# A change to a kernel

A Trainium2 kernel in Tile. Each change is traced through the code before it is run; then its result is given, and at the end why.

## The inputs

From the reference program:

~~~python
kernel_name = 'mk_xattn_ffn_d2_seqx_r4_760c85'
~~~

The reference program's inputs, by name, type and shape:

~~~text
x: float32 [16, 256, 256]
ctx_1024: float32 [16, 256, 256]
L0_xattn_Wq: float32 [256, 256]
L0_xattn_Wkv: float32 [32, 256]
L0_xattn_Wc: float32 [256, 256]
L0_ffn_Wr: float32 [8, 256]
L0_ffn_W1: float32 [8, 256, 1024]
L0_ffn_b1: float32 [8, 1024]
L0_ffn_W2: float32 [8, 1024, 256]
L0_ffn_b2: float32 [8, 256]
L1_xattn_ln_gamma: float32 [256]
L1_xattn_ln_beta: float32 [256]
L1_xattn_w_q: float32 [256, 1024]
L1_xattn_w_kv: float32 [256, 2048]
L1_xattn_w_out: float32 [1024, 256]
L1_xattn_b_out: float32 [256]
L1_xattn_gate: float32 [1]
L1_ffn_Wc: float32 [256, 32, 4]
L1_ffn_bc: float32 [32, 4]
L1_ffn_W1: float32 [32, 4, 256, 32]
L1_ffn_b1: float32 [32, 4, 32]
L1_ffn_W2: float32 [32, 4, 256, 32]
L1_ffn_b2: float32 [32, 4, 256]
~~~

## The kernel

This version passes the check below. Parts that the changes do not touch are left out, as marked.

~~~python
from contextlib import ExitStack
import concourse.bass as bass
import concourse.tile as tile
from concourse import mybir
from concourse.bass import ts
from concourse.masks import make_identity
F32 = mybir.dt.float32
AF = mybir.ActivationFunctionType
ALU = mybir.AluOpType
AX = mybir.AxisListType
PSUM = bass.MemoryType.PSUM
P = 128
B, S, D = 16, 256, 256
NT = B * S // P
DC = D // P
EPS = 1e-5
H = 16
DH0 = 16
DH1 = 64
INNER = H * DH1
KVW = 2 * P + DH0
E0 = 8
HID = 1024
HC = HID // P
TG = 512
NG = B * S // TG
G = 32
NE, SETS, F = 32, 4, 32
ES = NE * SETS
QT = 8
QG = QT * P // G
class Net:
    def __init__(self, ctx, tc, a):
# ... lines 34 to 36 left out
        self.cst = ctx.enter_context(tc.tile_pool(name="cst", bufs=1))
        self.ident = self.cst.tile([P, P], F32, name="ident")
        make_identity(nc, self.ident)
        self.rev = self.cst.tile([P, S], F32, name="rev")
        nc.gpsimd.iota(
            self.rev, pattern=[[-1, S]], base=S, channel_multiplier=0,
            allow_small_or_imprecise_dtypes=True,
        )
        self.eps = self.cst.tile([P, 1], F32, name="eps")
        nc.gpsimd.memset(self.eps, EPS)
        self.x = []
        for b in range(B):
            t = self.cst.tile([P, 2, D], F32, name=f"x_{b}")
            self.x.append(t)
    def xt(self, i):
        return self.x[i // 2][:, i % 2, :]
    def psum_pools(self, ctx, name):
        tc = self.tc
        self.ps_lg = ctx.enter_context(tc.tile_pool(name=f"{name}_lg", bufs=2, space=PSUM))
        self.ps_tr = ctx.enter_context(tc.tile_pool(name=f"{name}_tr", bufs=2, space=PSUM))
        self.ps_mm = ctx.enter_context(tc.tile_pool(name=f"{name}_mm", bufs=2, space=PSUM))
    def evac(self, out, in_, scale=None):
        nc = self.nc
        self.flip ^= 1
        if self.flip:
            if scale is None:
                nc.vector.tensor_copy(out, in_)
            else:
                nc.vector.tensor_scalar(out, in_, scale, None, ALU.mult)
        else:
            nc.scalar.activation(out, in_, AF.Copy, scale=1.0 if scale is None else scale)
    def stats_tiles(self, pool, name):
        mv = pool.tile([P, NT, 2], F32, name=f"{name}_mv")
        rs = pool.tile([P, NT], F32, name=f"{name}_rs")
        return mv, rs
    def stats(self, pool, src, mv, i):
        nc = self.nc
        st = pool.tile([P, 6], F32, tag="bnst", name="bnst", bufs=4)
        nc.vector.bn_stats(st, src)
        nc.vector.bn_aggr(mv[:, i, :], st)
    def rstd(self, mv, rs, i0, i1):
        nc = self.nc
        nc.scalar.activation(rs[:, i0:i1], mv[:, i0:i1, 1], AF.Sqrt, bias=self.eps)
        nc.vector.reciprocal(rs[:, i0:i1], rs[:, i0:i1])
    def normed(self, out, src, mv, rs, i):
        self.nc.vector.tensor_scalar(
            out, src, mv[:, i, 0:1], rs[:, i : i + 1], ALU.subtract, ALU.mult
        )
    def attention(self, work, small, q, k, v, dh, pos, o):
        nc = self.nc
        for lt in range(2):
            for hg in range(H // 4):
                lg = self.ps_lg.tile([P, 4, S], F32, tag="lg", name="lg")
# ... lines 90 to 92 left out
                nmx = small.tile([P, 4], F32, tag="nmx", name="nmx")
                nc.vector.tensor_reduce(nmx, lg, AX.X, ALU.max, negate=True)
                ex = work.tile([P, 4, S], F32, tag="ex", name="ex")
                den = small.tile([P, 4], F32, tag="den", name="den")
# ... lines 97 to 102 left out
                rden = small.tile([P, 4], F32, tag="rden", name="rden")
                nc.vector.reciprocal(rden, den)
                exT = work.tile([P, 2, 4, P], F32, tag="exT", name="exT")
                for mc in range(2):
                    tr = self.ps_tr.tile([P, 4, P], F32, tag="tr", name="tr")
# ... lines 108 to 110 left out
                ov = self.ps_mm.tile([P, 4, dh], F32, tag="mm", name="ov")
# ... lines 112 to 118 left out
                nc.vector.tensor_tensor(
                    o[:, lt, ts(hg, 4), :], ov,
                    rden.unsqueeze(2).to_broadcast([P, 4, dh]), ALU.mult,
                )
    def layer0_attention(self, mv1):
        nc, tc, a = self.nc, self.tc, self.a
        with ExitStack() as ctx:
            self.psum_pools(ctx, "a")
            wp = ctx.enter_context(tc.tile_pool(name="a_w", bufs=1))
            work = ctx.enter_context(tc.tile_pool(name="a_work", bufs=3))
            big = ctx.enter_context(tc.tile_pool(name="a_big", bufs=2))
            small = ctx.enter_context(tc.tile_pool(name="a_small", bufs=6))
# ... lines 131 to 135 left out
            wq = wp.tile([P, DC, D], F32, name="wq")
            nc.gpsimd.dma_start(wq, a["L0_WqT"].rearrange("(c p) e -> p c e", p=P))
            wc = wp.tile([P, DC, D], F32, name="wc")
            nc.gpsimd.dma_start(wc, a["L0_WcT"].rearrange("(c p) e -> p c e", p=P))
            wkv = wp.tile([P, DC, 2 * DH0], F32, name="wkv")
            nc.gpsimd.dma_start(wkv, a["L0_WkvT"].rearrange("(c p) e -> p c e", p=P))
            wkp = wp.tile([P, DC, KVW], F32, name="wkp")
# ... lines 143 to 157 left out
            for b in range(B):
                xb, ctxT = self.x[b], self.ctxT[b]
                xn = work.tile([P, 2, D], F32, tag="xn", name="xn")
                for t in range(2):
                    self.normed(xn[:, t, :], xb[:, t, :], mv, rs, 2 * b + t)
                xnT = work.tile([P, DC, S], F32, tag="xnT", name="xnT")
                tr = self.ps_tr.tile([P, DC, 2, P], F32, tag="tr", name="tr")
# ... lines 165 to 168 left out
                qT = big.tile([P, DC, S], F32, tag="qT", name="qT")
                mm = self.ps_mm.tile([P, DC, S], F32, tag="mm", name="mm")
# ... lines 171 to 177 left out
                kvp = big.tile([P, 2, KVW], F32, tag="kvp", name="kvp")
                for mc in range(2):
                    mm = self.ps_mm.tile([P, KVW], F32, tag="mm", name="mm")
# ... lines 181 to 186 left out
                sc = self.ps_mm.tile([P, 2, S], F32, tag="mm", name="sc")
# ... lines 188 to 193 left out
                best = small.tile([P, 2], F32, tag="best", name="best")
                nc.vector.tensor_reduce(best, sc, AX.X, ALU.max)
                key = work.tile([P, 2, S], F32, tag="key", name="key")
# ... lines 197 to 201 left out
                first = small.tile([P, 2], F32, tag="first", name="first")
                nc.vector.tensor_reduce(first, key, AX.X, ALU.max)
                hot = work.tile([P, 2, S], F32, tag="hot", name="hot")
# ... lines 205 to 208 left out
                hotT = big.tile([P, 2, S], F32, tag="hotT", name="hotT")
                tr = self.ps_tr.tile([P, 2, 2, P], F32, tag="tr", name="tr")
# ... lines 211 to 214 left out
                kT = big.tile([P, 2, S], F32, tag="kT", name="kT")
                mm = self.ps_mm.tile([P, 2, S], F32, tag="mm", name="mm")
# ... lines 217 to 223 left out
                vv = big.tile([P, 2, DH0], F32, tag="vv", name="vv")
                mm = self.ps_mm.tile([P, 2, DH0], F32, tag="mm", name="mm")
# ... lines 226 to 232 left out
                o = big.tile([P, 2, H, DH0], F32, tag="o", name="o")
# ... lines 234 to 241 left out
                oT = big.tile([P, DC, S], F32, tag="oT", name="oT")
                tr = self.ps_tr.tile([P, DC, 2, P], F32, tag="tr", name="tr")
# ... lines 244 to 248 left out
                mm = self.ps_mm.tile([P, 2, D], F32, tag="mm", name="mm")
                for t in range(2):
                    for c in range(DC):
# ... lines 252 to 254 left out
                        )
                nc.vector.tensor_tensor(xb, xb, mm, ALU.add)
                for t in range(2):
                    self.stats(small, xb[:, t, :], mv1, 2 * b + t)
    def layer0_experts(self, mv1, rs1, mv2):
        nc, tc, a = self.nc, self.tc, self.a
        with ExitStack() as ctx:
            ps_h = ctx.enter_context(tc.tile_pool(name="b_psh", bufs=4, space=PSUM))
            ps_y = ctx.enter_context(tc.tile_pool(name="b_psy", bufs=4, space=PSUM))
            keep = ctx.enter_context(tc.tile_pool(name="b_keep", bufs=1))
            wp = ctx.enter_context(tc.tile_pool(name="b_w", bufs=2))
            hp = ctx.enter_context(tc.tile_pool(name="b_h", bufs=2))
            work = ctx.enter_context(tc.tile_pool(name="b_work", bufs=3))
            small = ctx.enter_context(tc.tile_pool(name="b_small", bufs=4))
            wr = keep.tile([P, DC, E0], F32, name="wr")
            nc.gpsimd.dma_start(wr, a["L0_WrT"].rearrange("(c p) e -> p c e", p=P))
            b1 = keep.tile([P, E0, HC], F32, name="b1")
            nc.gpsimd.dma_start(b1, a["L0_b1T"].rearrange("p (e h) -> p e h", h=HC))
            b2 = keep.tile([E0, D], F32, name="b2")
            nc.gpsimd.dma_start(b2, a["L0_b2"])
            self.rstd(mv1, rs1, 0, NT)
            xnT = []
            rl = keep.tile([P, NT, E0], F32, name="rl")
            for g in range(NG):
                xT = keep.tile([P, DC, TG], F32, name=f"xnT_{g}")
                xnT.append(xT)
                trs = []
                for c in range(DC):
                    tr = ps_h.tile([P, TG // P, P], F32, tag="h", name=f"tr{c}")
                    trs.append(tr)
                for t in range(TG // P):
                    i = g * (TG // P) + t
                    xn = work.tile([P, D], F32, tag="xn", name="xn")
                    self.normed(xn, self.xt(i), mv1, rs1, i)
                    for c in range(DC):
                        nc.tensor.transpose(trs[c][:, t, :], xn[:, ts(c, P)], self.ident)
                for c in range(DC):
                    self.evac(xT[:, c, :], trs[c].rearrange("p t l -> p (t l)"))
                lo = ps_y.tile([P, TG // P, E0], F32, tag="y", name="lo")
                for t in range(TG // P):
                    for c in range(DC):
                        nc.tensor.matmul(
                            lo[:, t, :], xT[:, c, ts(t, P)], wr[:, c, :],
                            start=(c == 0), stop=(c == DC - 1),
                        )
                self.evac(rl[:, ts(g, TG // P), :], lo)
            comb = self.top2(keep, small, rl)
            for b in range(B):
                ct = ps_y.tile([P, 2, P], F32, tag="y", name="ct")
                for t in range(2):
                    nc.tensor.matmul(
                        ct[0:E0, t, :], comb[:, 2 * b + t, :], self.ident, start=True, stop=True
                    )
                cT = small.tile([E0, 2, P], F32, tag="cT", name="cT", bufs=2)
                self.evac(cT, ct[0:E0])
                bb = ps_y.tile([P, 2, D], F32, tag="y", name="bb")
                for t in range(2):
                    nc.tensor.matmul(bb[:, t, :], cT[:, t, :], b2, start=True, stop=True)
                nc.vector.tensor_tensor(self.x[b], self.x[b], bb, ALU.add)
            for e in range(E0):
                w1 = wp.tile([P, DC, HID], F32, tag="w1", name="w1")
                nc.sync.dma_start(w1, a["L0_W1"][e].rearrange("(c p) h -> p c h", p=P))
                w2 = wp.tile([P, HC, D], F32, tag="w2", name="w2")
                nc.sync.dma_start(w2, a["L0_W2"][e].rearrange("(c p) d -> p c d", p=P))
                for g in range(NG):
                    hT = hp.tile([P, HC, TG], F32, tag="hT", name="hT")
                    for hc in range(HC):
                        ph = ps_h.tile([P, TG], F32, tag="h", name="ph")
                        for c in range(DC):
                            nc.tensor.matmul(
                                ph, w1[:, c, ts(hc, P)], xnT[g][:, c, :],
                                start=(c == 0), stop=(c == DC - 1),
                            )
                        nc.scalar.activation(
                            hT[:, hc, :], ph, AF.Gelu, bias=b1[:, e, hc : hc + 1]
                        )
                    for t in range(TG // P):
                        i = g * (TG // P) + t
                        py = ps_y.tile([P, D], F32, tag="y", name="py")
                        for hc in range(HC):
                            nc.tensor.matmul(
                                py, hT[:, hc, ts(t, P)], w2[:, hc, :],
                                start=(hc == 0), stop=(hc == HC - 1),
                            )
                        xi = self.xt(i)
                        nc.vector.scalar_tensor_tensor(
                            xi, py, comb[:, i, e : e + 1], xi, ALU.mult, ALU.add
                        )
                        if e == E0 - 1:
                            self.stats(small, xi, mv2, i)
    def top2(self, keep, small, rl):
        nc = self.nc
        shape = [P, NT, E0]
        rev = self.rev[:, 0:E0].unsqueeze(1).to_broadcast(shape)
        def wide(t):
            return t.unsqueeze(2).to_broadcast(shape)
        def tmp(name):
            return keep.tile([P, NT], F32, name=name)
        mx, sm = tmp("r_mx"), tmp("r_sm")
        nc.vector.tensor_reduce(mx, rl, AX.X, ALU.max)
        pr = keep.tile(shape, F32, name="r_pr")
        nc.vector.tensor_tensor(pr, rl, wide(mx), ALU.subtract)
        nc.scalar.activation(pr, pr, AF.Exp)
        nc.vector.tensor_reduce(sm, pr, AX.X, ALU.add)
        nc.vector.reciprocal(sm, sm)
        nc.vector.tensor_tensor(pr, pr, wide(sm), ALU.mult)
        comb = keep.tile(shape, F32, name="r_comb")
        left = keep.tile(shape, F32, name="r_left")
        hit = keep.tile(shape, F32, name="r_hit")
        top, first = tmp("r_top"), tmp("r_first")
        for n in range(2):
            src = pr if n == 0 else left
            nc.vector.tensor_reduce(top, src, AX.X, ALU.max)
            nc.vector.tensor_tensor(hit, src, wide(top), ALU.is_equal)
            nc.vector.tensor_tensor(hit, hit, rev, ALU.mult)
            nc.vector.tensor_reduce(first, hit, AX.X, ALU.max)
            nc.vector.tensor_tensor(hit, hit, wide(first), ALU.is_equal)
            if n == 0:
                nc.vector.scalar_tensor_tensor(left, hit, -2.0, pr, ALU.mult, ALU.add)
                nc.vector.tensor_tensor(comb, hit, pr, ALU.mult)
            else:
                nc.vector.tensor_tensor(hit, hit, pr, ALU.mult)
                nc.vector.tensor_tensor(comb, comb, hit, ALU.add)
        return comb
    def load_layer1_attention(self, pool):
        nc, a = self.nc, self.a
        self.w_q = pool.tile([P, DC, INNER], F32, name="w_q")
        nc.gpsimd.dma_start(self.w_q, a["L1_w_q"].rearrange("(c p) n -> p c n", p=P))
        self.w_kv = pool.tile([P, DC, 2 * INNER], F32, name="w_kv")
        nc.gpsimd.dma_start(self.w_kv, a["L1_w_kv"].rearrange("(c p) n -> p c n", p=P))
        self.w_out = pool.tile([P, INNER // P, D], F32, name="w_out")
        nc.gpsimd.dma_start(self.w_out, a["L1_w_out"].rearrange("(c p) n -> p c n", p=P))
        self.gamma = pool.tile([P, DC], F32, name="gamma")
        nc.gpsimd.dma_start(self.gamma, a["L1_gammaT"])
        self.beta = pool.tile([P, DC], F32, name="beta")
        nc.gpsimd.dma_start(self.beta, a["L1_betaT"])
        self.b_out = pool.tile([P, D], F32, name="b_out")
        nc.gpsimd.dma_start(self.b_out, a["L1_b_out"].partition_broadcast(P))
        self.gate = pool.tile([P, 1], F32, name="gate")
        nc.gpsimd.dma_start(self.gate, a["L1_gate"].partition_broadcast(P))
    def layer1_attention(self, mv2, mv3):
        nc, tc = self.nc, self.tc
        NC = INNER // P
        with ExitStack() as ctx:
            self.psum_pools(ctx, "c")
            keep = ctx.enter_context(tc.tile_pool(name="c_keep", bufs=1))
            work = ctx.enter_context(tc.tile_pool(name="c_work", bufs=2))
            big = ctx.enter_context(tc.tile_pool(name="c_big", bufs=2))
            one = ctx.enter_context(tc.tile_pool(name="c_one", bufs=1))
            small = ctx.enter_context(tc.tile_pool(name="c_small", bufs=6))
            rs2 = keep.tile([P, NT], F32, name="ln2_rs")
            self.rstd(mv2, rs2, 0, NT)
            mvi, rsi = self.stats_tiles(keep, "ln2i")
            for i in range(NT):
                y = work.tile([P, D], F32, tag="y", name="y")
                self.normed(y, self.xt(i), mv2, rs2, i)
                self.stats(small, y, mvi, i)
            self.rstd(mvi, rsi, 0, NT)
            tg = keep.tile([P, 1], F32, name="tg")
            nc.scalar.activation(tg, self.gate, AF.Tanh)
            for b in range(B):
                xb, ctxT = self.x[b], self.ctxT[b]
                kT = big.tile([P, NC, S], F32, tag="kT", name="kT")
                for n in range(0, NC, 2):
                    mm = self.ps_mm.tile([P, 2, S], F32, tag="mm", name="mm")
# ... lines 420 to 426 left out
                vv = big.tile([P, 2, INNER], F32, tag="vv", name="vv")
                for mc in range(2):
                    for n in range(2):
                        mm = self.ps_mm.tile([P, 512], F32, tag="mm", name="mm")
                        for c in range(DC):
# ... lines 432 to 435 left out
                            )
                        self.evac(vv[:, mc, ts(n, 512)], mm)
                xn = work.tile([P, 2, D], F32, tag="xn", name="xn")
                for t in range(2):
                    i = 2 * b + t
                    self.normed(xn[:, t, :], xb[:, t, :], mv2, rs2, i)
                    self.normed(xn[:, t, :], xn[:, t, :], mvi, rsi, i)
                xnT = work.tile([P, DC, S], F32, tag="xnT", name="xnT")
                tr = self.ps_tr.tile([P, DC, 2, P], F32, tag="tr", name="tr")
# ... lines 445 to 452 left out
                qT = big.tile([P, NC, S], F32, tag="qT", name="qT")
                for n in range(0, NC, 2):
                    mm = self.ps_mm.tile([P, 2, S], F32, tag="mm", name="mm")
# ... lines 456 to 462 left out
                o = one.tile([P, 2, H, DH1], F32, tag="o", name="o")
# ... lines 464 to 471 left out
                oT = one.tile([P, NC, S], F32, tag="oT", name="oT")
                for n in range(0, NC, 2):
                    tr = self.ps_tr.tile([P, 2, 2, P], F32, tag="tr", name="tr")
# ... lines 475 to 479 left out
                mm = self.ps_mm.tile([P, 2, D], F32, tag="mm", name="mm")
# ... lines 481 to 486 left out
                up = work.tile([P, 2, D], F32, tag="up", name="up")
# ... lines 488 to 493 left out
    def layer1_experts(self, mv3, out):
        nc, tc, a = self.nc, self.tc, self.a
        NGR = NT * P // G
        with ExitStack() as ctx:
            self.psum_pools(ctx, "d")
            keep = ctx.enter_context(tc.tile_pool(name="d_keep", bufs=1))
            wc = keep.tile([P, DC, ES], F32, name="wc")
            nc.sync.dma_start(wc, a["L1_Wc"].rearrange("(c p) n -> p c n", p=P))
            bc = keep.tile([ES, 1], F32, name="bc")
            nc.sync.dma_start(bc, a["L1_bc"])
            tie = keep.tile([ES, G], F32, name="tie")
            nc.sync.dma_start(tie, a["tie"].partition_broadcast(ES))
            b1 = keep.tile([P, NE], F32, name="b1")
            nc.sync.dma_start(b1, a["L1_b1T"])
            b2 = keep.tile([ES, D], F32, name="b2")
            nc.sync.dma_start(b2, a["L1_b2"])
            w2 = keep.tile([P, NE, D], F32, name="w2")
            permT = keep.tile([ES, NT * P], F32, name="permT")
            inner = keep.tile([P, NE, NGR], F32, name="inner")
            rs3 = keep.tile([P, NT], F32, name="ln3_rs")
            self.rstd(mv3, rs3, 0, NT)
            with ExitStack() as part:
                self.pick(part, wc, bc, tie, b1, w2, permT, inner, mv3, rs3)
            with ExitStack() as part:
                self.put_back(part, b2, w2, permT, inner, out)
    def pick(self, ctx, wc, bc, tie, b1, w2, permT, inner, mv3, rs3):
        nc, tc, a = self.nc, self.tc, self.a
        one = ctx.enter_context(tc.tile_pool(name="d_one", bufs=1))
        work = ctx.enter_context(tc.tile_pool(name="d_work", bufs=2))
        small = ctx.enter_context(tc.tile_pool(name="d_small", bufs=4))
        w1 = one.tile([P, DC, ES, F], F32, name="w1")
# ... lines 525 to 531 left out
        HT = TG // P
        wide = [ES, TG // G, G]
        for q in range(NT // QT):
            pk = one.tile([P, DC, ES, QG], F32, tag="pk", name="pk")
            for half in range(QT // HT):
                i0 = q * QT + half * HT
                xn = work.tile([P, HT, D], F32, tag="xn", name="xn")
                for t in range(HT):
                    self.normed(xn[:, t, :], self.xt(i0 + t), mv3, rs3, i0 + t)
                xT = work.tile([P, DC, TG], F32, tag="xT", name="xT")
                for c in range(DC):
                    tr = self.ps_tr.tile([P, HT, P], F32, tag="tr", name="tr")
# ... lines 544 to 546 left out
                mm = self.ps_mm.tile([ES, TG], F32, tag="mm", name="mm")
# ... lines 548 to 551 left out
                lo = work.tile(wide, F32, tag="lo", name="lo")
# ... lines 553 to 556 left out
                mx = small.tile([ES, TG // G], F32, tag="mx", name="mx")
# ... lines 558 to 563 left out
                perm = work.tile([P, HT, ES], F32, tag="perm", name="perm")
                tr = self.ps_tr.tile([P, HT, ES], F32, tag="tr", name="tr")
# ... lines 566 to 568 left out
                for t in range(HT):
                    for g0 in range(0, P // G, 2):
                        lg = self.ps_lg.tile([P, 2, 512], F32, tag="lg", name="lg")
# ... lines 572 to 584 left out
            for eh in range(2):
                mm = self.ps_mm.tile([P, NE // 2, QG], F32, tag="mm", name="mm")
# ... lines 587 to 601 left out
    def put_back(self, ctx, b2, w2, permT, inner, out):
        nc, tc = self.nc, self.tc
        NGR, GT = NT * P // G, P // G
        one = ctx.enter_context(tc.tile_pool(name="e_one", bufs=1))
        work = ctx.enter_context(tc.tile_pool(name="e_work", bufs=3))
        for c in range(DC):
            res = one.tile([P, NGR, ES], F32, tag="res", name="res")
            rv = res.rearrange("p g (e s) -> p s e g", s=SETS)
            EB = 512 // NGR
            for eb in range(NE // EB):
                for s0 in range(0, SETS, 2):
                    lg = self.ps_lg.tile([P, 2, EB, NGR], F32, tag="lg", name="lg")
# ... lines 614 to 622 left out
            for b in range(B):
                acc = self.ps_mm.tile([P, 2, P], F32, tag="mm", name="acc")
                for t in range(2):
                    i = 2 * b + t
                    tr = self.ps_tr.tile([ES, GT, P], F32, tag="tr", name="tr")
                    for g in range(GT):
                        nc.tensor.transpose(tr[:, g, :], res[:, i * GT + g, :], self.ident)
                    rr = work.tile([ES, GT, P], F32, tag="rr", name="rr")
# ... lines 631 to 642 left out
    def run(self, out):
        tc = self.tc
        mv1, rs1 = self.stats_tiles(self.cst, "ln1")
        mv2 = self.cst.tile([P, NT, 2], F32, name="ln2_mv")
        mv3 = self.cst.tile([P, NT, 2], F32, name="ln3_mv")
        with tc.tile_pool(name="ac", bufs=1) as ac:
            self.ctxT = []
            for b in range(B):
                t = ac.tile([P, DC, S], F32, name=f"ctxT_{b}")
                self.ctxT.append(t)
            self.layer0_attention(mv1)
            self.load_layer1_attention(ac)
            self.layer0_experts(mv1, rs1, mv2)
            self.layer1_attention(mv2, mv3)
        self.layer1_experts(mv3, out)
def network(tc, a, out):
    with ExitStack() as ctx:
        Net(ctx, tc, a).run(out)
def _laid_out(i):
    import numpy as np
    i = {k: np.asarray(v) for k, v in i.items()}
# ... lines 664 to 690 left out
def kernel(**inputs):
# ... lines 692 to 696 left out
    for name, v in _laid_out(inputs).items():
        v = np.ascontiguousarray(v)
        arrays[f"in_{name}"] = v
        args[name] = nc.dram_tensor(
            f"in_{name}", v.shape, mybir.dt.from_np(v.dtype), kind="ExternalInput"
        ).ap()
    out = nc.dram_tensor("out_x", (B, S, D), F32, kind="ExternalOutput").ap()
# ... lines 704 to 708 left out
~~~

## The check

Each version is built for the chip and then run in the instruction-level simulator with its race detector on. The run must end, and the outputs must be finite and agree with the reference within bounds. A version can fail by a data race, a semaphore race, a deadlock, NaN or inf, wrong values, a read of memory that it has not written, or a refusal by the build. The simulator fills memory that was never written with NaN and refuses most reads of bytes that still belong to an earlier tile. Tile gives a tile its slot at its first write; tiles of one tag take their slots in the order in which the code first writes them, while other ready work may be reordered; a deadlock over slots is found when the kernel is built.

## Change 1, to the kernel above

~~~diff
--- before.py
+++ after.py
@@ -1,10 +1,11 @@
-from contextlib import ExitStack
+from contextlib import ExitStack, nullcontext
 import concourse.bass as bass
 import concourse.tile as tile
 from concourse import mybir
 from concourse.bass import ts
 from concourse.masks import make_identity
 F32 = mybir.dt.float32
+I32 = mybir.dt.int32
 AF = mybir.ActivationFunctionType
 ALU = mybir.AluOpType
 AX = mybir.AxisListType
@@ -22,8 +23,11 @@
 E0 = 8
 HID = 1024
 HC = HID // P
+TOP = 2
+RT = 256
+REGION = B * S
+NPASS = (TOP * B * S + E0 * (RT - 1)) // RT
 TG = 512
-NG = B * S // TG
 G = 32
 NE, SETS, F = 32, 4, 32
 ES = NE * SETS
@@ -44,6 +48,8 @@
         )
         self.eps = self.cst.tile([P, 1], F32, name="eps")
         nc.gpsimd.memset(self.eps, EPS)
+        self.mhalf = self.cst.tile([P, 2], F32, name="mhalf")
+        nc.gpsimd.memset(self.mhalf, -0.5)
         self.x = []
         for b in range(B):
             t = self.cst.tile([P, 2, D], F32, name=f"x_{b}")
@@ -78,6 +84,11 @@
         nc = self.nc
         nc.scalar.activation(rs[:, i0:i1], mv[:, i0:i1, 1], AF.Sqrt, bias=self.eps)
         nc.vector.reciprocal(rs[:, i0:i1], rs[:, i0:i1])
+    def rstd2(self, mv, rs, i):
+        nc = self.nc
+        r = rs[:, i : i + 2]
+        nc.gpsimd.tensor_scalar(r, mv[:, i : i + 2, 1], EPS, None, ALU.add)
+        nc.gpsimd.tensor_tensor(r, r, self.mhalf, ALU.pow)
     def normed(self, out, src, mv, rs, i):
         self.nc.vector.tensor_scalar(
             out, src, mv[:, i, 0:1], rs[:, i : i + 1], ALU.subtract, ALU.mult
@@ -120,7 +131,7 @@
                     o[:, lt, ts(hg, 4), :], ov,
                     rden.unsqueeze(2).to_broadcast([P, 4, dh]), ALU.mult,
                 )
-    def layer0_attention(self, mv1):
+    def layer0_attention(self, mv1, rs1):
         nc, tc, a = self.nc, self.tc, self.a
         with ExitStack() as ctx:
             self.psum_pools(ctx, "a")
@@ -133,6 +144,7 @@
                 nc.scalar.dma_start(
                     self.ctxT[b], a["ctxT"][b].rearrange("(c p) m -> p c m", p=P)
                 )
+            self.clear_regions(wp)
             wq = wp.tile([P, DC, D], F32, name="wq")
             nc.gpsimd.dma_start(wq, a["L0_WqT"].rearrange("(c p) e -> p c e", p=P))
             wc = wp.tile([P, DC, D], F32, name="wc")
@@ -256,126 +268,270 @@
                 nc.vector.tensor_tensor(xb, xb, mm, ALU.add)
                 for t in range(2):
                     self.stats(small, xb[:, t, :], mv1, 2 * b + t)
-    def layer0_experts(self, mv1, rs1, mv2):
-        nc, tc, a = self.nc, self.tc, self.a
-        with ExitStack() as ctx:
-            ps_h = ctx.enter_context(tc.tile_pool(name="b_psh", bufs=4, space=PSUM))
-            ps_y = ctx.enter_context(tc.tile_pool(name="b_psy", bufs=4, space=PSUM))
-            keep = ctx.enter_context(tc.tile_pool(name="b_keep", bufs=1))
-            wp = ctx.enter_context(tc.tile_pool(name="b_w", bufs=2))
-            hp = ctx.enter_context(tc.tile_pool(name="b_h", bufs=2))
-            work = ctx.enter_context(tc.tile_pool(name="b_work", bufs=3))
-            small = ctx.enter_context(tc.tile_pool(name="b_small", bufs=4))
-            wr = keep.tile([P, DC, E0], F32, name="wr")
-            nc.gpsimd.dma_start(wr, a["L0_WrT"].rearrange("(c p) e -> p c e", p=P))
-            b1 = keep.tile([P, E0, HC], F32, name="b1")
-            nc.gpsimd.dma_start(b1, a["L0_b1T"].rearrange("p (e h) -> p e h", h=HC))
-            b2 = keep.tile([E0, D], F32, name="b2")
-            nc.gpsimd.dma_start(b2, a["L0_b2"])
-            self.rstd(mv1, rs1, 0, NT)
-            xnT = []
-            rl = keep.tile([P, NT, E0], F32, name="rl")
-            for g in range(NG):
-                xT = keep.tile([P, DC, TG], F32, name=f"xnT_{g}")
-                xnT.append(xT)
-                trs = []
-                for c in range(DC):
-                    tr = ps_h.tile([P, TG // P, P], F32, tag="h", name=f"tr{c}")
-                    trs.append(tr)
-                for t in range(TG // P):
-                    i = g * (TG // P) + t
-                    xn = work.tile([P, D], F32, tag="xn", name="xn")
-                    self.normed(xn, self.xt(i), mv1, rs1, i)
-                    for c in range(DC):
-                        nc.tensor.transpose(trs[c][:, t, :], xn[:, ts(c, P)], self.ident)
-                for c in range(DC):
-                    self.evac(xT[:, c, :], trs[c].rearrange("p t l -> p (t l)"))
-                lo = ps_y.tile([P, TG // P, E0], F32, tag="y", name="lo")
-                for t in range(TG // P):
-                    for c in range(DC):
-                        nc.tensor.matmul(
-                            lo[:, t, :], xT[:, c, ts(t, P)], wr[:, c, :],
-                            start=(c == 0), stop=(c == DC - 1),
-                        )
-                self.evac(rl[:, ts(g, TG // P), :], lo)
-            comb = self.top2(keep, small, rl)
-            for b in range(B):
-                ct = ps_y.tile([P, 2, P], F32, tag="y", name="ct")
-                for t in range(2):
-                    nc.tensor.matmul(
-                        ct[0:E0, t, :], comb[:, 2 * b + t, :], self.ident, start=True, stop=True
-                    )
-                cT = small.tile([E0, 2, P], F32, tag="cT", name="cT", bufs=2)
-                self.evac(cT, ct[0:E0])
-                bb = ps_y.tile([P, 2, D], F32, tag="y", name="bb")
-                for t in range(2):
-                    nc.tensor.matmul(bb[:, t, :], cT[:, t, :], b2, start=True, stop=True)
-                nc.vector.tensor_tensor(self.x[b], self.x[b], bb, ALU.add)
-            for e in range(E0):
-                w1 = wp.tile([P, DC, HID], F32, tag="w1", name="w1")
-                nc.sync.dma_start(w1, a["L0_W1"][e].rearrange("(c p) h -> p c h", p=P))
-                w2 = wp.tile([P, HC, D], F32, tag="w2", name="w2")
-                nc.sync.dma_start(w2, a["L0_W2"][e].rearrange("(c p) d -> p c d", p=P))
-                for g in range(NG):
-                    hT = hp.tile([P, HC, TG], F32, tag="hT", name="hT")
-                    for hc in range(HC):
-                        ph = ps_h.tile([P, TG], F32, tag="h", name="ph")
-                        for c in range(DC):
-                            nc.tensor.matmul(
-                                ph, w1[:, c, ts(hc, P)], xnT[g][:, c, :],
-                                start=(c == 0), stop=(c == DC - 1),
-                            )
-                        nc.scalar.activation(
-                            hT[:, hc, :], ph, AF.Gelu, bias=b1[:, e, hc : hc + 1]
-                        )
-                    for t in range(TG // P):
-                        i = g * (TG // P) + t
-                        py = ps_y.tile([P, D], F32, tag="y", name="py")
-                        for hc in range(HC):
-                            nc.tensor.matmul(
-                                py, hT[:, hc, ts(t, P)], w2[:, hc, :],
-                                start=(hc == 0), stop=(hc == HC - 1),
-                            )
-                        xi = self.xt(i)
-                        nc.vector.scalar_tensor_tensor(
-                            xi, py, comb[:, i, e : e + 1], xi, ALU.mult, ALU.add
-                        )
-                        if e == E0 - 1:
-                            self.stats(small, xi, mv2, i)
-    def top2(self, keep, small, rl):
+                self.route(work, small, b, mv1, rs1)
+    def routing_tiles(self, ctx):
+        nc, a = self.nc, self.a
+        keep = ctx.enter_context(self.tc.tile_pool(name="r_keep", bufs=1))
+        dram = ctx.enter_context(
+            self.tc.tile_pool(name="r_dram", bufs=1, space=bass.MemoryType.DRAM)
+        )
+        self.xs = dram.tile([E0 * REGION, D], F32, name="xs")
+        self.ys = dram.tile([NPASS * RT, D], F32, name="ys")
+        self.wr = keep.tile([P, DC, E0], F32, name="wr")
+        nc.gpsimd.dma_start(self.wr, a["L0_WrT"].rearrange("(c p) e -> p c e", p=P))
+        self.b2 = keep.tile([E0, D], F32, name="b2")
+        nc.gpsimd.dma_start(self.b2, a["L0_b2"])
+        self.pos = keep.tile([P, TOP, NT], F32, name="pos")
+        self.row_in = keep.tile([P, TOP, NT], I32, name="row_in")
+        self.row_out = keep.tile([P, TOP, NT], I32, name="row_out")
+        self.hits = keep.tile([P, TOP, NT, E0], F32, name="hits")
+        self.gates = keep.tile([P, NT, TOP], F32, name="gates")
+        self.base = keep.tile([P, E0], F32, name="base")
+        nc.gpsimd.memset(self.base, 0.0)
+        self.region = keep.tile([P, E0], F32, name="region")
+        nc.gpsimd.iota(
+            self.region, pattern=[[REGION, E0]], base=0, channel_multiplier=0,
+            allow_small_or_imprecise_dtypes=True,
+        )
+        self.ones = keep.tile([P, P], F32, name="ones")
+        nc.gpsimd.memset(self.ones, 1.0)
+        self.before = keep.tile([P, P], F32, name="before")
+        nc.gpsimd.affine_select(
+            self.before, self.ones, pattern=[[1, P]], compare_op=ALU.is_gt, fill=0.0,
+            base=0, channel_multiplier=-1,
+        )
+    def clear_regions(self, pool):
+        zero = pool.tile([P, 8 * D], F32, name="zero")
+        self.nc.gpsimd.memset(zero, 0.0)
+        rows = self.xs.rearrange("(p n r) d -> p n (r d)", p=P, r=8)
+        for n in range(0, rows.shape[1], 8):
+            self.nc.sync.dma_start(
+                rows[:, n : n + 8, :], zero.unsqueeze(1).to_broadcast([P, 8, 8 * D])
+            )
+    def route(self, work, small, b, mv, rs):
         nc = self.nc
-        shape = [P, NT, E0]
-        rev = self.rev[:, 0:E0].unsqueeze(1).to_broadcast(shape)
+        shape = [P, 2, E0]
+        xb = self.x[b]
+        self.rstd2(mv, rs, 2 * b)
+        xn = work.tile([P, 2, D], F32, tag="rxn", name="rxn")
+        for t in range(2):
+            self.normed(xn[:, t, :], xb[:, t, :], mv, rs, 2 * b + t)
+        xnT = work.tile([P, DC, S], F32, tag="xnT", name="rxnT")
+        tr = self.ps_tr.tile([P, DC, 2, P], F32, tag="tr", name="tr")
+        for c in range(DC):
+            for t in range(2):
+                nc.tensor.transpose(tr[:, c, t, :], xn[:, t, ts(c, P)], self.ident)
+        self.evac(xnT, tr.rearrange("p c t l -> p c (t l)"))
+        lo = self.ps_mm.tile(shape, F32, tag="mm", name="lo")
+        for t in range(2):
+            for c in range(DC):
+                nc.tensor.matmul(
+                    lo[:, t, :], xnT[:, c, ts(t, P)], self.wr[:, c, :],
+                    start=(c == 0), stop=(c == DC - 1),
+                )
         def wide(t):
             return t.unsqueeze(2).to_broadcast(shape)
-        def tmp(name):
-            return keep.tile([P, NT], F32, name=name)
+        def tmp(name, sh=None):
+            return small.tile(sh or [P, 2], F32, tag=name, name=name, bufs=2)
         mx, sm = tmp("r_mx"), tmp("r_sm")
-        nc.vector.tensor_reduce(mx, rl, AX.X, ALU.max)
-        pr = keep.tile(shape, F32, name="r_pr")
-        nc.vector.tensor_tensor(pr, rl, wide(mx), ALU.subtract)
+        nc.vector.tensor_reduce(mx, lo, AX.X, ALU.max)
+        pr = tmp("r_pr", shape)
+        nc.vector.tensor_tensor(pr, lo, wide(mx), ALU.subtract)
         nc.scalar.activation(pr, pr, AF.Exp)
         nc.vector.tensor_reduce(sm, pr, AX.X, ALU.add)
         nc.vector.reciprocal(sm, sm)
         nc.vector.tensor_tensor(pr, pr, wide(sm), ALU.mult)
-        comb = keep.tile(shape, F32, name="r_comb")
-        left = keep.tile(shape, F32, name="r_left")
-        hit = keep.tile(shape, F32, name="r_hit")
-        top, first = tmp("r_top"), tmp("r_first")
-        for n in range(2):
-            src = pr if n == 0 else left
+        rev = self.rev[:, 0:E0].unsqueeze(1).to_broadcast(shape)
+        left, both = tmp("r_left", shape), tmp("r_both", shape)
+        hits = []
+        for k in range(TOP):
+            src = pr if k == 0 else left
+            top = self.gates[:, 2 * b : 2 * b + 2, k]
+            hit, first = self.hits[:, k, 2 * b : 2 * b + 2, :], tmp("r_first")
             nc.vector.tensor_reduce(top, src, AX.X, ALU.max)
             nc.vector.tensor_tensor(hit, src, wide(top), ALU.is_equal)
             nc.vector.tensor_tensor(hit, hit, rev, ALU.mult)
             nc.vector.tensor_reduce(first, hit, AX.X, ALU.max)
             nc.vector.tensor_tensor(hit, hit, wide(first), ALU.is_equal)
-            if n == 0:
+            if k == 0:
                 nc.vector.scalar_tensor_tensor(left, hit, -2.0, pr, ALU.mult, ALU.add)
-                nc.vector.tensor_tensor(comb, hit, pr, ALU.mult)
-            else:
-                nc.vector.tensor_tensor(hit, hit, pr, ALU.mult)
-                nc.vector.tensor_tensor(comb, comb, hit, ALU.add)
-        return comb
+            hits.append(hit)
+        nc.vector.tensor_tensor(both, hits[0], hits[1], ALU.add)
+        pf = self.ps_mm.tile([P, 3, E0], F32, tag="mm", name="pf")
+        nc.tensor.matmul(pf[:, 0, :], self.before, both[:, 0, :], start=True, stop=True)
+        nc.tensor.matmul(pf[:, 1, :], self.before, both[:, 1, :], start=True, stop=False)
+        nc.tensor.matmul(pf[:, 1, :], self.ones, both[:, 0, :], start=False, stop=True)
+        nc.tensor.matmul(pf[:, 2, :], self.ones, both[:, 0, :], start=True, stop=False)
+        nc.tensor.matmul(pf[:, 2, :], self.ones, both[:, 1, :], start=False, stop=True)
+        row = tmp("r_row", shape)
+        at = tmp("r_at", [P, E0])
+        nc.vector.tensor_tensor(at, self.base, self.region, ALU.add)
+        nc.vector.tensor_tensor(
+            row, pf[:, 0:2, :], at.unsqueeze(1).to_broadcast(shape), ALU.add
+        )
+        nc.vector.tensor_tensor(self.base, self.base, pf[:, 2, :], ALU.add)
+        for k in range(TOP):
+            one, ps = tmp("r_one", shape), self.pos[:, k, 2 * b : 2 * b + 2]
+            nc.vector.tensor_tensor(one, hits[k], row, ALU.mult)
+            nc.vector.tensor_reduce(ps, one, AX.X, ALU.add)
+            nc.vector.tensor_copy(self.row_in[:, k, 2 * b : 2 * b + 2], ps)
+        for t in range(2):
+            for k in range(TOP):
+                nc.gpsimd.indirect_dma_start(
+                    self.xs,
+                    bass.IndirectOffsetOnAxis(
+                        ap=self.row_in[:, k, 2 * b + t : 2 * b + t + 1], axis=0
+                    ),
+                    xn[:, t, :], None,
+                )
+        nc.vector.tensor_tensor(both, both, pr, ALU.mult)
+        ct = self.ps_mm.tile([P, 2, P], F32, tag="mm", name="ct")
+        for t in range(2):
+            nc.tensor.matmul(ct[0:E0, t, :], both[:, t, :], self.ident, start=True, stop=True)
+        cT = small.tile([E0, 2, P], F32, tag="cT", name="cT", bufs=2)
+        self.evac(cT, ct[0:E0])
+        bb = self.ps_mm.tile([P, 2, D], F32, tag="mm", name="bb")
+        for t in range(2):
+            nc.tensor.matmul(bb[:, t, :], cT[:, t, :], self.b2, start=True, stop=True)
+        nc.vector.tensor_tensor(xb, xb, bb, ALU.add)
+    def passes(self, pool):
+        nc = self.nc
+        shape, wide = [P, E0, REGION // RT], [P, NPASS, E0]
+        def tmp(name, sh):
+            return pool.tile(sh, F32, name=name)
+        mul = tmp("q_mul", [P, REGION // RT])
+        nc.gpsimd.iota(
+            mul, pattern=[[RT, REGION // RT]], base=0, channel_multiplier=0,
+            allow_small_or_imprecise_dtypes=True,
+        )
+        num = tmp("q_num", [P, NPASS])
+        nc.gpsimd.iota(
+            num, pattern=[[1, NPASS]], base=0, channel_multiplier=0,
+            allow_small_or_imprecise_dtypes=True,
+        )
+        more = tmp("q_more", shape)
+        nc.vector.tensor_tensor(
+            more, self.base.unsqueeze(2).to_broadcast(shape),
+            mul.unsqueeze(1).to_broadcast(shape), ALU.is_gt,
+        )
+        need, end = tmp("q_need", [P, E0]), tmp("q_end", [P, E0])
+        nc.vector.tensor_reduce(need, more, AX.X, ALU.add)
+        nc.vector.tensor_tensor_scan(end, need, need, 0.0, ALU.add, ALU.bypass)
+        done, skip = tmp("q_done", wide), tmp("q_skip", wide)
+        nc.vector.tensor_tensor(
+            done, end.unsqueeze(1).to_broadcast(wide), num.unsqueeze(2).to_broadcast(wide),
+            ALU.is_le,
+        )
+        nc.vector.tensor_tensor(skip, done, need.unsqueeze(1).to_broadcast(wide), ALU.mult)
+        ex, at, both = tmp("q_ex", [P, NPASS]), tmp("q_at", [P, NPASS]), tmp("q_both", [P, 2, NPASS])
+        nc.vector.tensor_reduce(ex, done, AX.X, ALU.add)
+        nc.vector.tensor_reduce(at, skip, AX.X, ALU.add)
+        nc.vector.tensor_tensor(at, num, at, ALU.subtract)
+        nc.vector.tensor_scalar(both[:, 1, :], ex, float(E0 - 1), None, ALU.min)
+        nc.vector.tensor_scalar(at, at, float(REGION // RT - 1), float(RT), ALU.min, ALU.mult)
+        nc.vector.scalar_tensor_tensor(
+            both[:, 0, :], both[:, 1, :], float(REGION), at, ALU.mult, ALU.add
+        )
+        which = pool.tile([P, 2, NPASS], I32, name="q_which")
+        nc.vector.tensor_copy(which, both)
+        shift = tmp("q_shift", [P, E0])
+        nc.vector.tensor_tensor(shift, end, need, ALU.subtract)
+        nc.vector.scalar_tensor_tensor(
+            shift, shift, float(RT), self.region, ALU.mult, ALU.subtract
+        )
+        sh = [P, NT, E0]
+        for k in range(TOP):
+            one, by = tmp(f"q_one{k}", sh), tmp(f"q_by{k}", [P, NT])
+            nc.vector.tensor_tensor(
+                one, self.hits[:, k], shift.unsqueeze(1).to_broadcast(sh), ALU.mult
+            )
+            nc.vector.tensor_reduce(by, one, AX.X, ALU.add)
+            nc.vector.tensor_tensor(self.row_out[:, k, :], by, self.pos[:, k, :], ALU.add)
+        return which
+    def layer0_experts(self, mv2):
+        nc, tc, a = self.nc, self.tc, self.a
+        with ExitStack() as ctx:
+            ps_t = ctx.enter_context(tc.tile_pool(name="b_pst", bufs=2, space=PSUM))
+            ps_h = ctx.enter_context(tc.tile_pool(name="b_psh", bufs=4, space=PSUM))
+            ps_y = ctx.enter_context(tc.tile_pool(name="b_psy", bufs=2, space=PSUM))
+            keep = ctx.enter_context(tc.tile_pool(name="b_keep", bufs=1))
+            wp = ctx.enter_context(tc.tile_pool(name="b_w", bufs=2))
+            work = ctx.enter_context(tc.tile_pool(name="b_work", bufs=2))
+            small = ctx.enter_context(tc.tile_pool(name="b_small", bufs=4))
+            which = self.passes(keep)
+            last = None
+            for n in range(NPASS):
+                with tc.issue_after(last.ins) if last is not None else nullcontext():
+                    r0 = nc.sync.value_load(
+                        which[0:1, 0, n : n + 1], min_val=0, max_val=E0 * REGION - RT
+                    )
+                    e = nc.sync.value_load(
+                        which[0:1, 1, n : n + 1], min_val=0, max_val=E0 - 1
+                    )
+                w1 = wp.tile([P, DC, HID], F32, tag="w1", name="w1")
+                nc.sync.dma_start(
+                    w1, a["L0_W1"][bass.ds(e, 1)].rearrange("o (c p) h -> p (o c) h", p=P)
+                )
+                b1 = wp.tile([P, HC], F32, tag="b1", name="b1")
+                nc.sync.dma_start(
+                    b1, a["L0_b1T"].rearrange("p (e h) -> p e h", h=HC)[:, bass.ds(e, 1), :]
+                    .rearrange("p o h -> p (o h)"),
+                )
+                w2 = wp.tile([P, HC, D], F32, tag="w2", name="w2")
+                nc.sync.dma_start(
+                    w2, a["L0_W2"][bass.ds(e, 1)].rearrange("o (c p) d -> p (o c) d", p=P)
+                )
+                xg = work.tile([P, RT // P, D], F32, tag="xg", name="xg")
+                last = nc.sync.dma_start(
+                    xg, self.xs[bass.ds(r0, RT)].rearrange("(t p) d -> p t d", p=P)
+                )
+                xT = work.tile([P, DC, RT], F32, tag="xT", name="xT")
+                tr = ps_t.tile([P, DC, RT // P, P], F32, tag="t", name="tr")
+                for c in range(DC):
+                    for t in range(RT // P):
+                        nc.tensor.transpose(tr[:, c, t, :], xg[:, t, ts(c, P)], self.ident)
+                self.evac(xT, tr.rearrange("p c t l -> p c (t l)"))
+                hT = work.tile([P, HC, RT], F32, tag="hT", name="hT")
+                for h0 in range(0, HC, 2):
+                    ph = ps_h.tile([P, 2, RT], F32, tag="h", name="ph")
+                    for j in range(2):
+                        for c in range(DC):
+                            nc.tensor.matmul(
+                                ph[:, j, :], w1[:, c, ts(h0 + j, P)], xT[:, c, :],
+                                start=(c == 0), stop=(c == DC - 1),
+                            )
+                    for j in range(2):
+                        nc.scalar.activation(
+                            hT[:, h0 + j, :], ph[:, j, :], AF.Gelu,
+                            bias=b1[:, h0 + j : h0 + j + 1],
+                        )
+                py = ps_y.tile([P, RT // P, D], F32, tag="y", name="py")
+                for t in range(RT // P):
+                    for hc in range(HC):
+                        nc.tensor.matmul(
+                            py[:, t, :], hT[:, hc, ts(t, P)], w2[:, hc, :],
+                            start=(hc == 0), stop=(hc == HC - 1),
+                        )
+                yo = work.tile([P, RT // P, D], F32, tag="yo", name="yo")
+                nc.vector.tensor_copy(yo, py)
+                nc.sync.dma_start(
+                    self.ys[ts(n, RT)].rearrange("(t p) d -> p t d", p=P), yo
+                )
+    def collect(self, work, small, b, mv2):
+        nc = self.nc
+        for t in range(2):
+            i = 2 * b + t
+            xi = self.xt(i)
+            for k in range(TOP):
+                yg = work.tile([P, D], F32, tag="yg", name="yg", bufs=4)
+                nc.gpsimd.indirect_dma_start(
+                    yg, None, self.ys,
+                    bass.IndirectOffsetOnAxis(ap=self.row_out[:, k, i : i + 1], axis=0),
+                )
+                nc.vector.scalar_tensor_tensor(
+                    xi, yg, self.gates[:, i, k : k + 1], xi, ALU.mult, ALU.add
+                )
+            self.stats(small, xi, mv2, i)
     def load_layer1_attention(self, pool):
         nc, a = self.nc, self.a
         self.w_q = pool.tile([P, DC, INNER], F32, name="w_q")
@@ -403,13 +559,7 @@
             one = ctx.enter_context(tc.tile_pool(name="c_one", bufs=1))
             small = ctx.enter_context(tc.tile_pool(name="c_small", bufs=6))
             rs2 = keep.tile([P, NT], F32, name="ln2_rs")
-            self.rstd(mv2, rs2, 0, NT)
             mvi, rsi = self.stats_tiles(keep, "ln2i")
-            for i in range(NT):
-                y = work.tile([P, D], F32, tag="y", name="y")
-                self.normed(y, self.xt(i), mv2, rs2, i)
-                self.stats(small, y, mvi, i)
-            self.rstd(mvi, rsi, 0, NT)
             tg = keep.tile([P, 1], F32, name="tg")
             nc.scalar.activation(tg, self.gate, AF.Tanh)
             for b in range(B):
@@ -435,10 +585,16 @@
                                 start=(c == 0), stop=(c == DC - 1),
                             )
                         self.evac(vv[:, mc, ts(n, 512)], mm)
+                self.collect(work, small, b, mv2)
                 xn = work.tile([P, 2, D], F32, tag="xn", name="xn")
+                self.rstd2(mv2, rs2, 2 * b)
                 for t in range(2):
                     i = 2 * b + t
                     self.normed(xn[:, t, :], xb[:, t, :], mv2, rs2, i)
+                    self.stats(small, xn[:, t, :], mvi, i)
+                self.rstd2(mvi, rsi, 2 * b)
+                for t in range(2):
+                    i = 2 * b + t
                     self.normed(xn[:, t, :], xn[:, t, :], mvi, rsi, i)
                 xnT = work.tile([P, DC, S], F32, tag="xnT", name="xnT")
                 tr = self.ps_tr.tile([P, DC, 2, P], F32, tag="tr", name="tr")
@@ -645,14 +801,15 @@
         mv1, rs1 = self.stats_tiles(self.cst, "ln1")
         mv2 = self.cst.tile([P, NT, 2], F32, name="ln2_mv")
         mv3 = self.cst.tile([P, NT, 2], F32, name="ln3_mv")
-        with tc.tile_pool(name="ac", bufs=1) as ac:
+        with tc.tile_pool(name="ac", bufs=1) as ac, ExitStack() as ctx:
+            self.routing_tiles(ctx)
             self.ctxT = []
             for b in range(B):
                 t = ac.tile([P, DC, S], F32, name=f"ctxT_{b}")
                 self.ctxT.append(t)
-            self.layer0_attention(mv1)
+            self.layer0_attention(mv1, rs1)
             self.load_layer1_attention(ac)
-            self.layer0_experts(mv1, rs1, mv2)
+            self.layer0_experts(mv2)
             self.layer1_attention(mv2, mv3)
         self.layer1_experts(mv3, out)
 def network(tc, a, out):
~~~

### Trace

**Step 1. Hunks in order.**
- Imports `nullcontext`, `I32`; constants TOP=2, RT=256, REGION=4096, NPASS=(8192+8·255)//256=10232//256=39; `NG` removed.
- `mhalf` [P,2] in `cst`; `rstd2` on GpSimd (add, then `pow`).
- `layer0_attention` gains `rs1`, `clear_regions(wp)` (tile `zero`, 8 KiB per partition) and `route` per batch.
- `routing_tiles`: DRAM `xs` [32768,256], `ys` [9984,256]; pool `r_keep`.
- `route`: tags `rxn`, `xnT`, `tr`, `mm`; indirect scatter into `xs`.
- `passes`: tables `which`, `row_out`.
- `layer0_experts`: 39 passes, PSUM pools `b_pst`, `b_psh`, `b_psy`, SP `value_load`, dynamic DMAs, store to `ys`.
- `collect`: gather from `ys`, tag `yg` with bufs=4 in `c_work`.
- `layer1_attention`: statistics per batch.
- `run`: `r_keep` open over layers 0 and 1 attention.

**Step 2. Is `NG` still used?** Its printed uses are in the removed `layer0_experts`. `pick` is partly left out; its printed lines use `TG`, `HT`, `QT`. No printed use remains.

**Step 3. `clear_regions`.** `"(p n r) d -> p n (r d)"` with p=128, r=8 gives n=32768/1024=32. The loop runs n=0,8,16,24, each writing [128,8,2048]; together they cover all rows once. The source repeats with step 0; the Trainium skill, "DMA: Bandwidth & Descriptors", allows a repeated source and forbids only a repeated destination. `xs` is a pool tile, so the scatters depend on these writes through Tile's access history.

**Step 4. Slots in `route`.** Tag `mm` has 2 slots; the order of first writes is `mm` (output projection), `lo`, `pf`, `ct`, `bb`. `pf` needs the slot of `mm`, released after `tensor_tensor(xb, xb, mm)`. `ct` needs `lo` released: its last reader is `tensor_tensor(pr, lo, ...)`, upstream of `ct`. `bb` needs `pf` released: readers `row` and `self.base` depend on nothing later. `r_first` and `r_one` make two tiles per call with bufs=2. No cycle forms. `xn` is computed from `xb` before `xb += bb`, as in the old order where `xnT` preceded the bias.

**Step 5. Flags on `pf`.** [P,3,8] lies in one bank. Group 0 is a single start. Group 1 starts (clearing bits, keeping data of columns 0–7), then adds. Group 2 does likewise. Each group finishes before the next start, so none overwrites a partial sum.

**Step 6. Ranks.** `before[p,j]` is 1 where j−p>0, so `before.T @ both` counts earlier partitions. Tile t=1 adds all of tile 0; `pf[:,2]` is the batch total. `at` reads `base` before `base` is updated. For b=0, token 5, expert 3 chosen by two earlier tokens: row=12288+2. For k=1, `left` pushes the first hit to pr−2<0, so the experts differ and `both` is 0/1. An expert holds at most 4096 tokens, so rank≤4095 stays in its region, and rows are unique within and across scatters. `top` for k=1 equals `pr` there, so `gates` matches the old `comb`; `both*pr` matches it for the `b2` term.

**Step 7. `passes`.** Take counts of 1100 for experts 0–3 and 948 for 4–7 (sum 8192). `need`=5,5,5,5,4,4,4,4; the scan, read as a running sum, gives `end`=5,10,15,20,24,28,32,36. n=0: ex=0, at=0, r0=0. n=7: ex=1, at=2, r0=4096+512. n=35: ex=7, at=3. n=38: ex=8 clamped to 7, at=38−36=2, a repeat written to unused `ys` rows 9728–9983. The largest r0 is 28672+15·256=32512=`max_val`. `row_out`=(end−need)·256+rank; expert 1, rank 600 gives 1880, inside pass 7 (1792–2047), whose `xs` rows 4608–4863 include 4696. Sum of `need`≤39, so every gathered row is written. Padding rows are zeros from step 3, hence finite.

**Step 8. Experts loop.** PSUM: `tr` 512 floats ×2, `ph` 512 ×4, `py` 512 ×2: 8 banks. In `ph` and `py` the groups j and t run one after another, each with its own start. Registers: `issue_after(last.ins)` puts pass n's loads behind pass n−1's `xg` DMA, the last user of `r0` and `e`, all on SP. `w1` at n=2 waits for pass 0's matmuls, which need only earlier DMAs. SBUF here: `cst` ~35 KiB, `ac` ~65, `wp` ~32, `work` 28, small rest; well under 208.

**Step 9. Operands.** `rstd2` reads SBUF only on GpSimd. Whether GpSimd accepts `ALU.pow`, the Trainium skill does not say; this stays open. `tensor_tensor(pr, lo, wide(mx))`, `row` and `base` each take one PSUM input. `tensor_tensor(self.row_out[:,k,:], by, pos, add)` writes int32 from exact fp32 values below 2^24. `mv2[:, i]` is written in `collect` before `rstd2(mv2, rs2, 2*b)`; `mvi` is written before `rstd2(mvi,...)`. `collect` precedes every printed read of `xb` in that trip.

**Step 10. SBUF in `layer1_attention`, bytes per partition.**
- `cst`: ident 512, rev 1024, eps 32, mhalf 32, x 32768, mv1/mv2/mv3 768, rs1 128 = 35264.
- `ac`: ctxT 32768, w_q 8192, w_kv 16384, w_out 8192, gamma/beta/gate 96, b_out 1024 = 66656.
- `r_keep`: wr 64, b2 1024, pos/row_in/row_out/gates 1024, hits 2048, base/region 64, ones/before 1024 = 5248.
- `c_keep`: 128+256+128+32 = 544.
- `c_work` ×2: ex 8192, exT 8192, xn 4096, xnT 4096, up 4096, `yg` 4×1024=4096 = 32768.
- `c_big` ×2: kT, vv, qT at 8192 each = 49152.
- `c_one`: o 8192, oT 8192 = 16384.
- `c_small`: nmx, den, rden 6×32 each = 576, bnst 128 = 704.

Total: 35264+66656=101920; +5248=107168; +544=107712; +32768=140480; +49152=189632; +16384=206016; +704=206720.

The Trainium skill, "SBUF — State Buffer", gives about 208 KiB usable. The margin is about 6,100 bytes. The old version held `y` (2048) instead of `yg`, and lacked `r_keep` and `mhalf`: 199392. Growth is 7328 bytes. Tiles in left-out lines of `__init__`, `attention` and `layer1_attention` are not counted. On the printed tiles the pools fit.

**Step 11. SBUF in `layer0_attention`.** `ac` reserves 66656 if sized whole; with `cst` and `r_keep` that is 107168. `a_w`: wq, wc 4096, wkv 256, wkp 2176, zero 8192 ≈ 14.7 KB. `a_work` ×3: ex, exT 24576; xn, xnT, key, hot, rxn 30720. `a_big` ×2: about 25 KB. `a_small` with `cT` 2048 and routing temporaries: about 3.9 KB. The sum is about 206 KB, with weight staging lines left out; it fits on printed tiles by roughly 6.7 KB.

**Step 12. DRAM ordering.** `xs` and `ys` are reached through data-dependent offsets, but each instruction names the whole tile or a slice of it. The `xg` loads follow the 64 scatters and the gathers follow the 39 stores in trace order, which is what Tile's dependency tracking orders.

**Step 13. Weighing.** No fault is certain. The possible ones rank: a build refusal (tight SBUF in steps 10–11, GpSimd `pow`, the scan), then an unordered DRAM access. The riskiest new access is the `xg` read of `xs[bass.ds(r0, RT)]` over padding rows, closed by `self.clear_regions(wp)`. The forecast is a pass, with refusal as the main alternative.

Verdict before the run: it passes the check (chance of passing: 60 in 100).

### Result

The version passed the check. It also gave the right result on a Trainium2 chip.

## Why change 1 passed

A near version produced NaN or inf:

~~~text
NonfiniteError: xs_97 has 27392 nan elements, 41.796875%
~~~

From that version to this one (the hunks that bear on the fault; 7 others are left out):

~~~diff
--- before.py
+++ after.py
@@ -145,4 +145,5 @@
                     self.ctxT[b], a["ctxT"][b].rearrange("(c p) m -> p c m", p=P)
                 )
+            self.clear_regions(wp)
             wq = wp.tile([P, DC, D], F32, name="wq")
             nc.gpsimd.dma_start(wq, a["L0_WqT"].rearrange("(c p) e -> p c e", p=P))
@@ -297,4 +301,12 @@
             base=0, channel_multiplier=-1,
         )
+    def clear_regions(self, pool):
+        zero = pool.tile([P, 8 * D], F32, name="zero")
+        self.nc.gpsimd.memset(zero, 0.0)
+        rows = self.xs.rearrange("(p n r) d -> p n (r d)", p=P, r=8)
+        for n in range(0, rows.shape[1], 8):
+            self.nc.sync.dma_start(
+                rows[:, n : n + 8, :], zero.unsqueeze(1).to_broadcast([P, 8, 8 * D])
+            )
     def route(self, work, small, b, mv, rs):
         nc = self.nc
~~~

The weakest place is the fixed-size load `xg` from `self.xs[bass.ds(r0, RT)]`. `route` scatters TOP·B·S = 8192 rows into the 32768 rows of `xs`, while each pass reads a full RT = 256 rows. An expert's last block is usually part filled, and the spare passes, clamped by `ALU.min`, can read rows that no scatter touched.

The deciding rule is the checker's: the simulator fills never-written memory with NaN, and the message shows a read of such bytes stopping the run. `self.clear_regions(wp)` closes this. With p=128 and r=8, `rows.shape[1]` is 32, and four DMAs of 8 blocks each write zeros over every row of `xs` once, traced ahead of the scatters.

The near version has neither the call nor the method. Its message fits one pass: 27392 / 0.41796875 = 65536 = 256 × 256 elements, and 27392 / 256 = 107 whole rows unwritten beside 149 scattered. The message names `xs_97` but no instruction; in the printed code the `xg` load is the only read of `xs`.

`collect` gathers only the rows of real tokens, so padding rows are computed and never added to `x`. The version without the zeros was not run on a chip, as far as shown, so harm there is unknown. This version was right on the chip.

The trace in hindsight. Steps 3 and 7 decided it: the zero fill covers all 32768 rows, so padding rows are finite, and step 13 named the `xg` read and `self.clear_regions(wp)`, the line the near version lacks. One clause of step 8 is false: the `xg` DMA uses `r0` only, and the last user of `e` is the `w2` load, which the code writes before it. The slip did not change the outcome.

Steps 10 and 11 summed printed tiles only (206720 bytes, and 206304 on recount) and so rested on left-out lines. Step 7 guessed the scan to be a running sum, step 8 guessed what `issue_after` does for registers, and step 12 assumed that Tile orders indirect and dynamic DRAM accesses. The build accepted `ALU.pow` on GpSimd, the scan and the SBUF totals, the race detector reported nothing, and the chip run was right for these inputs.

To carry over. When a change scatters a data-dependent number of rows into a DRAM tile and reads it back in fixed-size blocks, check who writes the rows past each count, including those read by clamped spare passes. Then recount that the fill covers the whole tile before the first scatter.
